# A change to a kernel

A Trainium2 kernel in raw Bass. Each change is traced through the code before it is run; then its result is given, and at the end why.

## The inputs

From the reference program:

~~~python
kernel_name = 'mk_vit_tower_cls_d1_tok_img768_r4_37ea9d'
~~~

The reference program's inputs, by name, type and shape:

~~~text
x: float32 [8, 3, 128, 128]
cls_tok: float32 [1, 1, 192]
L0_tok_patch_w: float32 [192, 3, 16, 16]
L0_tok_patch_b: float32 [192]
L0_tok_ln_g: float32 [192]
L0_tok_ln_b: float32 [192]
L0_tok_qkv_w: float32 [192, 576]
L0_tok_qkv_b: float32 [576]
L0_tok_proj_w: float32 [192, 192]
L0_tok_proj_b: float32 [192]
L0_tok_ff1_w: float32 [192, 768]
L0_tok_ff1_b: float32 [768]
L0_tok_ff2_w: float32 [768, 192]
L0_tok_ff2_b: float32 [192]
L0_attn_qkv_w: float32 [576, 192]
L0_attn_proj_w: float32 [192, 192]
L0_attn_proj_b: float32 [192]
L0_attn_rand_matrix: float32 [12, 16, 32]
L0_ffn_norm1_w: float32 [192]
L0_ffn_norm1_b: float32 [192]
L0_ffn_qkv_w: float32 [576, 192]
L0_ffn_qkv_b: float32 [576]
L0_ffn_proj_w: float32 [192, 192]
L0_ffn_proj_b: float32 [192]
L0_ffn_norm2_w: float32 [192]
L0_ffn_norm2_b: float32 [192]
L0_ffn_w_gate: float32 [192, 8]
L0_ffn_W1: float32 [8, 192, 768]
L0_ffn_b1: float32 [8, 768]
L0_ffn_W2: float32 [8, 768, 192]
L0_ffn_b2: float32 [8, 192]
~~~

## The kernel

This version passes the check below. Parts that the changes do not touch are left out, as marked.

~~~python
from contextlib import ExitStack
import numpy as np
import concourse.bass as bass
from concourse import mybir
F32 = mybir.dt.float32
F32R = mybir.dt.float32r
ALU = mybir.AluOpType
ACT = mybir.ActivationFunctionType
AXX = mybir.AxisListType.X
IMAGES = 8
PATCHES = 64
TOKENS = PATCHES + 1
D = 192
CH = 96
KC = D // CH
HEADS = 12
HD = D // HEADS
# ... lines 18 to 23 stand in the diff
GROUPS = 2
GI = IMAGES // GROUPS
ALL = IMAGES * TOKENS
NG = GI * TOKENS
GATE_ROWS = 104
GATE_TILES = ALL // GATE_ROWS
EPS = 1e-5
DENOM_EPS = 1e-12
# ... lines 32 to 40 stand in the diff
    with ctx:
        def sem(name):
# ... lines 43 to 48 left out
        def place(name, shape, at, dt=F32):
            return nc.alloc_sbuf_tensor_at(name, shape, dt, offset=at)
# ... lines 51 to 57 stand in the diff
        mean_w = own("mean_w", [CH, CH])
        cols96 = own("cols96", [CH, 2 * len(COLS96)])
        cols128 = own("cols128", [128, sum(w for _, w in COLS128)])
        w_gate = own("w_gate", [CH, KC, EXPERTS])
        b2 = own("b2", [EXPERTS, D])
        proj_b_eff = own("proj_b_eff", [CH, 2, KC])
        eps_col = own("eps_col", [CH, 1])
        eps_eps_col = own("eps_eps_col", [CH, 1])
# ... lines 66 to 77 stand in the diff
        nrm = own("nrm", [CH, KC, ALL])
        at_xc = reserve(4 * KC * ALL)
        at_sq = reserve(4 * KC * ALL)
        at_z = reserve(4 * KC * ALL)
        xc = place("xc", [CH, KC, ALL], at_xc)
# ... lines 83 to 88 left out
        ffo = nrm
        x1 = xp
        at_s1 = reserve(4 * (2 * KC * HIDDEN + 2 * FC * D))
        tok_off = [at_s1]
        def tok_place(name, shape):
            t = place(name, shape, tok_off[0])
            tok_off[0] += 4 * int(np.prod(shape[1:]))
# ... lines 96 to 108 stand in the diff
        at_u = reserve(4 * 4 * FC * ALL)
# ... lines 110 to 116 stand in the diff
        eprob = place("eprob", [TOKENS, HEADS, TOKENS], at_u + 3136)
        probT = place("probT", [TOKENS, HEADS, TOKENS], at_u + 6272)
        fq = place("fq", [128, HC, ALL], at_u + 4 * FC * ALL)
        fk = place("fk", [128, HC, ALL], at_u + 4 * FC * ALL + 4 * HC * ALL)
        flin = place("flin", [128, 2, NG], at_u + 4 * FC * ALL + 8 * HC * ALL)
        hg = place("hg", [128, FC, ALL], at_u)
        hh = place("hh", [128, FC, ALL], at_u + 4 * FC * ALL, F32R)
        hl = place("hl", [128, FC, ALL], at_u + 4 * 2 * FC * ALL, F32R)
        q_img = own("q_img", [128, HC, TOKENS])
        x_img = own("x_img", [CH, KC, TOKENS])
        vpad = own("vpad", [TOKENS, HEADS, PAD])
        rowmax = own("rowmax", [TOKENS, HEADS])
        den = own("den", [128, HC, TOKENS])
        rden = own("rden", [128, HC, TOKENS])
        lden = own("lden", [128, HC, TOKENS])
        kfeat = own("kfeat", [TOKENS, HC * 128])
        kvbd = own("kvbd", [128, HC, 128])
        w1f = own("w1f", [CH, KC, HIDDEN])
        w2f = own("w2f", [128, FC, D])
        n1, n2 = 4 * KC * HIDDEN, 4 * FC * D
# ... lines 137 to 154 left out
        ps = ctx.enter_context(nc.psum_tensor("ps", [128, 8, 512], F32))
# ... lines 156 to 165 left out
        loaded = {name: sem(f"loaded_{name}") for name, _ in loads}
# ... lines 167 to 176 left out
        ln_log = sem("ln_log")
# ... lines 178 to 186 left out
        ff2_taken = sem("ff2_taken")
        cls_set = sem("cls_set")
        q_ready = sem("q_ready")
        q_taken = sem("q_taken")
        k_ready = sem("k_ready")
        k_taken = sem("k_taken")
        q_copied = sem("q_copied")
        x_copied = sem("x_copied")
        s_ready = sem("s_ready")
        max_ready = sem("max_ready")
        sub_done = sem("sub_done")
        exp_done = sem("exp_done")
        pt_ready = sem("pt_ready")
        pt_taken = sem("pt_taken")
        v_ready = sem("v_ready")
# ... lines 202 to 206 left out
        o_done = sem("o_done")
        pbe_ready = sem("pbe_ready")
        pbe_done = sem("pbe_done")
        proj_ready = sem("proj_ready")
        proj_taken = sem("proj_taken")
        f_ready = sem("f_ready")
        f_lin = sem("f_lin")
        f_done = sem("f_done")
        qf_ready = sem("qf_ready")
        qf_done = sem("qf_done")
        kl_ready = sem("kl_ready")
# ... lines 218 to 221 left out
        perf_vready = sem("perf_vready")
# ... lines 223 to 226 left out
        perf_odone = sem("perf_odone")
# ... lines 228 to 245 left out
        e1_gelu = sem("e1_gelu")
# ... lines 247 to 255 left out
        def cols(g, tokens):
            return slice(g * GI * tokens, (g + 1) * GI * tokens)
        def mean_bank(n, g):
            return 4 * (n % 2) + 2 * g
        def var_bank(n, g):
# ... lines 261 to 269 stand in the diff
                k = slice(2 * i, 2 * i + 2)
                sp.dma_start(patch_w[:, k], dram["patch_w"][:, k]).then_inc(loaded[f"patch_w{i}"], 16)
# ... lines 272 to 299 left out
            for g in range(GROUPS):
                sp.wait_ge(out_ready, g + 1)
                sp.dma_start(out[:, :, cols(g, TOKENS)], outbuf[:, :, cols(g, TOKENS)]).then_inc(stored, 16)
# ... lines 303 to 314 stand in the diff
                one(0)
                rest()
                with pool.Fori(1, IMAGES) as b:
                    one(b)
            def lo1(s, u):
                pool.wait_ge(w1_hi, u + 1)
                nc.gpsimd.tensor_tensor(w1l[s][:], w1f[:], w1h[s][:].bitcast(F32), ALU.subtract).then_inc(w1_lo, 1)
# ... lines 322 to 340 stand in the diff
                nc.gpsimd.tensor_tensor(xl[:, :, c], nrm[:, :, c], xh[:, :, c].bitcast(F32),
                                        ALU.subtract).then_inc(xl_ready, 1)
# ... lines 343 to 352 left out
        def _(act):
# ... lines 354 to 359 left out
            def twice_scale(n, T, g):
                c = cols(g, T)
                act.wait_ge(ln_var, GROUPS * n + g + 1)
                nc.scalar.activation(rstd2[:, c], ps[0:CH, var_bank(n, g), 0:GI * T], ACT.Ln,
                                     scale=1.0 + EPS, bias=eps_eps_col[:, 0:1]).then_inc(twice_log, 1)
                act.wait_ge(twice_log, g + 1)
                nc.scalar.activation(rstd2[:, c], rstd2[:, c], ACT.Exp, scale=-0.5).then_inc(twice_rstd, 1)
            def scale(n, T, g):
                c, v = cols(g, T), GROUPS * n + g + 1
                act.wait_ge(ln_var, v)
                nc.scalar.activation(rstd[:, c], ps[0:CH, var_bank(n, g), 0:GI * T], ACT.Ln,
                                     bias=eps_col[:, 0:1]).then_inc(ln_log, 1)
                act.wait_ge(ln_log, v)
                nc.scalar.activation(rstd[:, c], rstd[:, c], ACT.Exp, scale=-0.5).then_inc(ln_rstd, 1)
            def gelus(f):
                for g in range(GROUPS):
                    for m in range(FC):
                        t = (f * GROUPS + g) * FC + m
                        act.wait_ge(ff1_ready, t + 1)
                        nc.scalar.activation(hid[:, m, cols(g, PATCHES)], ps[:, FF1_0 + t % 4, 0:GI * PATCHES],
# ... lines 380 to 390 stand in the diff
                    act.wait_ge(sub_done, n + 1)
                    act.wait_ge(pt_ready, n)
                    nc.scalar.activation(eprob[0:T, :, 0:T], prob[0:T, :, 0:T], ACT.Exp,
                                         scale=SCALE).then_inc(exp_done, 1)
                def take_v(b):
                    n = IMAGES * a + b
                    act.wait_ge(v_ready, n + 1)
                    nc.scalar.copy(vpad[0:T, :, 0:HD],
                                   ps[0:T, VB, 0:D].rearrange("p (h d) -> p h d", d=HD)).then_inc(v_taken, 1)
                def take_pt(b):
                    n = IMAGES * a + b
                    act.wait_ge(pt_ready, n + 1)
                    half = HEADS // 2
                    for j in range(2):
                        last = nc.scalar.copy(
                            probT[0:T, half * j:half * (j + 1), 0:T],
                            ps[0:T, PT0 + j, 0:half * T].rearrange("p (h t) -> p h t", t=T))
                    last.then_inc(pt_taken, 1)
                def reciprocal(b):
                    n = IMAGES * a + b
                    act.wait_ge(den_ready, n + 1)
                    nc.scalar.activation(lden[:, :, 0:T], den[:, :, 0:T], ACT.Ln).then_inc(den_log, 1)
                    act.wait_ge(den_log, n + 1)
                    nc.scalar.activation(rden[:, :, 0:T], lden[:, :, 0:T], ACT.Exp,
                                         scale=-1.0).then_inc(rden_ready, 1)
                exp(0)
                take_v(0)
                take_pt(0)
                with act.Fori(1, IMAGES) as b:
                    exp(b)
                    reciprocal(b - 1)
                    take_v(b)
                    take_pt(b)
                reciprocal(IMAGES - 1)
# ... lines 425 to 438 left out
                scale(0, PATCHES, g)
# ... lines 440 to 446 stand in the diff
            act.wait_ge(w1_loaded, 16)
            nc.scalar.copy(w1h[0][:], w1f[:]).then_inc(w1_hi, 1)
            def feature_input(t):
                act.wait_ge(f_ready, t + 1)
                if t >= 2:
                    act.wait_ge(f_done, t - 1)
                nc.scalar.activation(flin[:, t % 2, :], ps[:, t % 4, 0:NG], ACT.Identity,
                                     scale=col("feat_mul", 0), bias=col("feat_add", 0)).then_inc(f_lin, 1)
# ... lines 455 to 476 left out
            def key_features(b):
                act.wait_ge(kl_ready, b + 1)
                nc.scalar.activation(kfeat[:], ps[0:TOKENS, KLB, 0:HC * 128], ACT.Exp).then_inc(kf_done, 1)
                act.wait_ge(perf_vready, b + 1)
# ... lines 481 to 487 left out
            take_kv(IMAGES - 1)
# ... lines 489 to 491 left out
            squares(2, TOKENS, 1)
# ... lines 493 to 499 stand in the diff
                scale(3, TOKENS, g)
# ... lines 501 to 512 left out
            def gelu(u, m):
# ... lines 514 to 522 stand in the diff
                        rounded(u - 1, m)
# ... lines 524 to 533 left out
            for m in range(FC):
                if m >= FC - 2:
                    act.wait_ge(hidden_read, EXPERTS // 2 - 1 + m - (FC - 2))
                rounded(EXPERTS - 1, m)
        @block.vector
        def _(dve):
            def centre_tokens(n, T, src, g):
                dve.wait_ge(ln_mean, GROUPS * n + g + 1)
                mean = ps[0:CH, mean_bank(n, g), 0:GI * T].unsqueeze(1).to_broadcast([CH, KC, GI * T])
                c = cols(g, T)
                nc.vector.tensor_tensor(xc[:, :, c], src[:, :, c], mean, ALU.subtract).then_inc(ln_xc, 1)
            def scale_tokens(n, T, g, dst=z, by=rstd, ready=ln_rstd, turn=None):
                dve.wait_ge(ready, GROUPS * n + g + 1 if turn is None else turn)
                dve.wait_ge(ln_xc, GROUPS * n + g + 1)
                c = cols(g, T)
                nc.vector.tensor_tensor(dst[:, :, c], xc[:, :, c], by[:, c].unsqueeze(1).to_broadcast(
                    [CH, KC, GI * T]), ALU.mult).then_inc(ln_z, 1)
            def affine(n, g, w, b, dst, done):
                dve.wait_ge(ln_z, GROUPS * n + g + 1)
                for c in range(KC):
                    last = nc.vector.tensor_scalar(dst[:, c, cols(g, TOKENS)], z[:, c, cols(g, TOKENS)],
                                                   vec(w, c), vec(b, c), ALU.mult, ALU.add)
# ... lines 556 to 584 stand in the diff
                    dve.wait_ge(o_ready, n1)
                    o = ps[:, OB, 0:HC * T].rearrange("p (c t) -> p c t", t=T)
                    nc.vector.stream_shuffle(den[:, :, 0:T], o, shuffle).then_inc(den_ready, 1)
# ... lines 588 to 598 stand in the diff
            def take_proj(p, T, g, m, fn):
                dve.wait_ge(proj_ready, 4 * p + 2 * g + m + 1)
# ... lines 601 to 608 stand in the diff
            nc.vector.memset(eps_eps_col[:], EPS * EPS)
# ... lines 610 to 633 left out
            def take_ff2(f, g, m, fn):
                dve.wait_ge(ff2_ready, 4 * f + 2 * g + m + 1)
                fn(g, m, cols(g, PATCHES), ps[0:CH, 2 * g + m, 0:GI * PATCHES]).then_inc(ff2_taken, 1)
            for g in range(GROUPS):
                for m in range(KC):
# ... lines 639 to 653 stand in the diff
            nc.vector.tensor_copy(h_img[:, :, :, 0],
                                  vec("cls").unsqueeze(2).to_broadcast([CH, KC, IMAGES])).then_inc(cls_set, 1)
            def take_tokens(g, m):
                take_ff2(1, g, m, lambda g, m, c, p: nc.vector.scalar_tensor_tensor(
                    h_img[:, m, GI * g:GI * (g + 1), 1:TOKENS], p.rearrange("p (b t) -> p b t", t=PATCHES),
                    vec("tok_ff2_b", m), x1[:, m, c].rearrange("p (b t) -> p b t", t=PATCHES),
                    ALU.add, ALU.add))
            def feature(t):
# ... lines 662 to 664 left out
                nc.vector.tensor_tensor(dst[:, c % HC, cols(g, TOKENS)], flin[:, t % 2, :],
                                        ps[:, t % 4, 0:NG], ALU.mult).then_inc(f_done, 1)
# ... lines 667 to 678 left out
            def normalise(n):
                dve.wait_ge(consts_set, 4)
                dve.wait_ge(perf_oready, n)
                o = ps[:, POB, 0:HC * TOKENS].rearrange("p (c t) -> p c t", t=TOKENS)
                nc.vector.stream_shuffle(den[:], o, shuffle).then_inc(perf_den, 1)
                dve.wait_ge(perf_den, n)
                nc.vector.tensor_scalar(rden[:], den[:], DENOM_EPS, None, ALU.max).then_inc(clamp_done, 1)
                dve.wait_ge(clamp_done, n)
                nc.vector.reciprocal(lden[:], rden[:]).then_inc(perf_rden, 1)
                dve.wait_ge(perf_rden, n)
                nc.vector.tensor_tensor(oT[:, :, bass.ds((n - 1) * TOKENS, TOKENS)], o, lden[:],
                                        ALU.mult).then_inc(perf_odone, 1)
            def take_perf_proj(g, m):
                take_proj(1, TOKENS, g, m, lambda m, c, p: nc.vector.scalar_tensor_tensor(
                    h[:, m, c], p, vec("perf_proj_b", m), h[:, m, c], ALU.add, ALU.add))
            with dve.Fori(1, IMAGES) as n:
# ... lines 695 to 720 stand in the diff
                affine(3, g, "n2_w", "n2_b", nrm, aff)
                affine(3, g, "n2_w", "n2_b", xh, xh_ready)
                if g == 0:
                    centre_tokens(3, TOKENS, xp, 1)
            nc.vector.tensor_tensor(h[:], h[:], xp[:], ALU.add).then_inc(base_ready, 1)
            steps = [0]
            def step(ins):
                steps[0] += 1
                ins.then_inc(gchain, 1)
                dve.wait_ge(gchain, steps[0])
# ... lines 731 to 756 left out
            nc.vector.tensor_copy(gates_T[:, n:ALL], ps[0:EE, 6, 0:GATE_ROWS]).then_inc(gt_taken, 1)
            for g in range(GROUPS):
                dve.wait_ge(g0_ready, g + 1)
                nc.vector.tensor_copy(gate_b[0][:, cols(g, TOKENS)], ps[:, 4 + 3 * g, 0:NG]).then_inc(g0_taken, 1)
            def gate(t, m, s):
                dve.wait_ge(e1_gelu, t + 1)
                nc.vector.tensor_tensor(gh[m % 2][:], hg[:, m, :], gate_b[s][:], ALU.mult).then_inc(gated, 1)
            def iteration(u, s, turn, last=False):
                for m in range(FC):
# ... lines 766 to 770 left out
                    elif not last:
                        dve.wait_ge(g_loaded[1 - s], 16 * (turn + 1))
# ... lines 773 to 791 left out
        def _(pe):
            def product(dst, pairs):
                for i, (lhsT, rhs) in enumerate(pairs):
                    last = nc.tensor.matmul(dst, lhsT, rhs, start=i == 0, stop=i == len(pairs) - 1)
                return last
            def means(n, T, src, g):
                product(ps[0:CH, mean_bank(n, g), 0:GI * T],
                        [(mean_w[:], src[:, k, cols(g, T)]) for k in range(KC)]).then_inc(ln_mean, 1)
            def variances(n, T, g):
# ... lines 801 to 813 stand in the diff
                variances(n, T, 1)
            def feed_forward(f, src, wait_src):
# ... lines 816 to 824 left out
            def ff2_tile(f, g, m):
                pe.wait_ge(ff1_gelu, (f * GROUPS + g + 1) * FC)
                product(ps[0:CH, 2 * g + m, 0:GI * PATCHES],
                        [(ff2_w[:, k, m * CH:(m + 1) * CH], hid[:, k, cols(g, PATCHES)])
# ... lines 829 to 846 stand in the diff
                pe.wait_ge(x_copied, IMAGES * k + b + 1)
                if not (isinstance(b, int) and before + b == 0):
# ... lines 849 to 864 stand in the diff
                    if not (isinstance(n, int) and n == 0):
                        pe.wait_ge(v_taken, n)
                    product(ps[0:T, VB, 0:D],
                            [(x_img[:, c, 0:T], wv[blk][:, c, :]) for c in range(KC)]).then_inc(v_ready, 1)
                def transposes(n):
                    have("ident")
                    pe.wait_ge(exp_done, n + 1)
# ... lines 872 to 878 left out
                def output_free(n1):
                    if not (isinstance(n1, int) and n1 == 1):
                        pe.wait_ge(o_done, n1 - 1)
                def weigh(n1):
# ... lines 883 to 885 left out
                    for i in range(HEADS):
                        c, j = divmod(i, HPC)
# ... lines 888 to 910 stand in the diff
                output_free(first + IMAGES)
                weigh(first + IMAGES)
            def project(p, blk, T, g, m):
                product(ps[0:CH, proj_bank(p, g, m), 0:GI * T],
                        [(wo[blk][:, c, m * CH:(m + 1) * CH], oT[:, c, cols(g, T)])
                         for c in range(HC)]).then_inc(proj_ready, 1)
# ... lines 917 to 939 left out
            for g in range(GROUPS):
                for m in range(KC):
                    ff2_tile(0, g, m)
# ... lines 943 to 951 stand in the diff
            feed_forward(1, x1, lambda g: pe.wait_ge(proj_taken, 2 * (g + 1)))
            ff2_tile(1, 0, 0)
            ff2_tile(1, 0, 1)
            have("perf_wq", "perf_wk", "rand_w", "perf_wv", "perf_wo")
            def feature_product(t):
                g, c = divmod(t, 2 * HC)
                if t >= 4:
                    pe.wait_ge(f_done, t - 3)
                w = wq["perf"] if c < HC else wk["perf"]
                o = (c % HC) * 128
                product(ps[:, t % 4, 0:NG], [(w[:, k, o:o + 128], nrm[:, k, cols(g, TOKENS)])
                                             for k in range(KC)]).then_inc(f_ready, 1)
            def first_features():
                pe.wait_ge(ln_z, GROUPS + 1)
# ... lines 966 to 972 stand in the diff
                feature_product(t)
            for g in range(GROUPS):
                pe.wait_ge(f_done, 2 * HC * g + HC)
                for c in range(HC):
# ... lines 977 to 979 left out
                    product(ps[:, 4 + t % 2, 0:NG],
                            [(rand_w[:, c, :], fq[:, c, cols(g, TOKENS)])]).then_inc(qf_ready, 1)
            def key_logits(b):
                pe.wait_ge(q_copied, IMAGES + b + 1)
# ... lines 984 to 987 left out
                last.then_inc(kl_ready, 1)
# ... lines 989 to 997 left out
            def perf_out(b):
                pe.wait_ge(kv_taken, b + 1)
                if not (isinstance(b, int) and b == 0):
                    pe.wait_ge(perf_odone, b)
# ... lines 1002 to 1005 left out
            pe.wait_ge(f_done, 2 * GROUPS * HC)
# ... lines 1007 to 1018 left out
            pe.wait_ge(perf_odone, GI)
            project(1, "perf", TOKENS, 0, 0)
            project(1, "perf", TOKENS, 0, 1)
            perf_out(IMAGES - 1)
            have("ffn_wq", "ffn_wk", "ffn_wv", "ffn_wo", "w_gate", "b2")
# ... lines 1024 to 1039 stand in the diff
                                   [(nrm[:, k, t * GATE_ROWS:(t + 1) * GATE_ROWS], w_gate[:, k, :])
                                    for k in range(KC)])
                return last
# ... lines 1043 to 1050 stand in the diff
                pe.wait_ge(gchain, 13)
                for t in range(GATE_TILES):
                    bank, o = (5, t * GATE_ROWS) if t < 4 else (6, 0)
                    last = nc.tensor.transpose(ps[0:EXPERTS, bank, o:o + GATE_ROWS], gates[:, t, :],
# ... lines 1055 to 1067 left out
            def first_layer(u, s, m):
                t = FC * u + m
                if not (isinstance(t, int) and t < 2):
                    pe.wait_ge(e1_gelu, t - 1)
# ... lines 1072 to 1119 left out
            second_layer(EXPERTS - 2, 0, FC - 1).then_inc(hidden_read, 1)
            pe.wait_ge(w2_lo, EXPERTS)
            for m in range(FC):
                second_layer(EXPERTS - 1, 1, m, last_expert=True)
def positions():
# ... lines 1125 to 1127 left out
    table = np.zeros((PATCHES, D), np.float32)
    table[:, 0::2] = np.sin(angle)
    table[:, 1::2] = np.cos(angle)
    return table
# ... lines 1132 to 1143 stand in the diff
        return rows(out.reshape(HEADS * PAD, D), 128)
    def pad_vec(v):
        out = np.zeros((HEADS, PAD), np.float32)
        out[:, :HD] = v.reshape(HEADS, HD)
        return out.reshape(HC, 128).T
    o = {}
    x = a["x"].reshape(IMAGES, 3, 8, 16, 8, 16)
    o["patches"] = rows(x.transpose(1, 3, 5, 0, 2, 4).reshape(HIDDEN, IMAGES * PATCHES), 128)
    o["patch_w"] = rows(a["L0_tok_patch_w"].reshape(D, HIDDEN).T, 128)
    o["ff1_w"] = rows(a["L0_tok_ff1_w"], CH)
    o["ff2_w"] = rows(a["L0_tok_ff2_w"], 128)
# ... lines 1155 to 1162 stand in the diff
    for i in range(HEADS):
        c, j = divmod(i, HPC)
        r[c, j, :HD, j] = a["L0_attn_rand_matrix"][i]
        r[c, j, HD:, j] = 1.0
# ... lines 1167 to 1169 left out
    o["w1"] = a["L0_ffn_W1"].reshape(EXPERTS, KC, CH, HIDDEN).transpose(0, 2, 1, 3)
    o["w2"] = a["L0_ffn_W2"].reshape(EXPERTS, FC, 128, D).transpose(0, 2, 1, 3)
    v96 = {"patch_b": a["L0_tok_patch_b"], "tok_ln_g": a["L0_tok_ln_g"], "tok_ln_b": a["L0_tok_ln_b"],
           "tok_ff2_b": a["L0_tok_ff2_b"], "tok_proj_b": a["L0_tok_proj_b"],
# ... lines 1174 to 1179 stand in the diff
            "b1": a["L0_ffn_b1"].reshape(EXPERTS * FC, 128).T,
# ... lines 1181 to 1192 stand in the diff
    o["mean_w"] = np.full((CH, CH), 1.0 / D, np.float32)
    return {k: np.ascontiguousarray(v, dtype=np.float32) for k, v in o.items()}
# ... lines 1195 to 1206 left out
~~~

## The check

Each version is built for the chip and then run in the instruction-level simulator with its race detector on. The run must end, and the outputs must be finite and agree with the reference within bounds. A version can fail by a data race, a semaphore race, a deadlock, NaN or inf, wrong values, a read of memory that it has not written, or a refusal by the build. The simulator fills memory that was never written with NaN and refuses most reads of bytes that still belong to an earlier tile.

## Change 1, to the kernel above

~~~diff
--- before.py
+++ after.py
@@ -18,6 +18,7 @@
 PAD = 32
 HPC = 128 // PAD
 HC = HEADS // HPC
+HQ = HEADS // KC
 HIDDEN = 768
 FC = HIDDEN // 128
 EXPERTS = 8
@@ -32,9 +33,8 @@
 FEATURES = 2 * HD
 SCALE = float(HD) ** -0.5
 COLS96 = ["patch_b", "tok_ln_g", "tok_ln_b", "tok_ff2_b", "tok_proj_b", "perf_proj_b",
-          "n1_w", "n1_b", "ffn_proj_b", "n2_w", "n2_b", "cls"]
-COLS128 = [("tok_ff1_b", FC), ("tok_q_b", HC), ("tok_k_b", HC), ("tok_v_b", HC),
-           ("ffn_q_b", HC), ("ffn_k_b", HC), ("ffn_v_b", HC), ("b1", EXPERTS * FC),
+          "n1_w", "n1_b", "ffn_proj_b", "n2_w", "n2_b", "cls", "tok_q_b", "tok_k_b", "ffn_q_b", "ffn_k_b"]
+COLS128 = [("tok_ff1_b", FC), ("tok_v_b", HC), ("ffn_v_b", HC), ("b1", EXPERTS * FC),
            ("feat_add", 1), ("feat_mul", 1)]
 def build_tower(nc, dram, out):
     ctx = ExitStack()
@@ -51,7 +51,7 @@
         def own(name, shape, dt=F32):
             return place(name, shape, reserve(4 * int(np.prod(shape[1:]))), dt)
         ident = own("ident", [128, 128])
-        headmask = own("headmask", [128, HPC])
+        headmask = own("headmask", [CH, HQ])
         earlier = own("earlier", [128, EXPERTS, EXPERTS])
         pos = own("pos", [CH, KC, PATCHES])
         pos_b = own("pos_b", [CH, KC, PATCHES])
@@ -66,12 +66,11 @@
         def vec(name, c=None):
             i = 2 * COLS96.index(name)
             return cols96[:, i:i + KC] if c is None else cols96[:, i + c:i + c + 1]
+        def place128(name):
+            return sum(w for _, w in COLS128[:[n for n, _ in COLS128].index(name)])
         def col(name, j):
-            i = 0
-            for n, w in COLS128:
-                if n == name:
-                    return cols128[:, i + j:i + j + 1]
-                i += w
+            i = place128(name) + j
+            return cols128[:, i:i + 1]
         h = own("h", [CH, KC, ALL])
         x2 = own("x2", [CH, KC, ALL])
         xp = own("xp", [CH, KC, ALL])
@@ -96,13 +95,14 @@
             return t
         ff1_w = tok_place("ff1_w", [CH, KC, HIDDEN])
         ff2_w = tok_place("ff2_w", [128, FC, D])
-        wq = {"tok": tok_place("tok_wq", [CH, KC, HC * 128])}
-        wk = {"tok": tok_place("tok_wk", [CH, KC, HC * 128])}
+        wq = {"tok": tok_place("tok_wq", [CH, KC, D])}
+        wk = {"tok": tok_place("tok_wk", [CH, KC, D])}
         wv = {"tok": tok_place("tok_wv", [CH, KC, D])}
         wo = {"tok": tok_place("tok_wo", [128, HC, D])}
         for blk in ("perf", "ffn"):
-            wq[blk] = own(f"{blk}_wq", [CH, KC, HC * 128])
-            wk[blk] = own(f"{blk}_wk", [CH, KC, HC * 128])
+            width = HC * 128 if blk == "perf" else D
+            wq[blk] = own(f"{blk}_wq", [CH, KC, width])
+            wk[blk] = own(f"{blk}_wk", [CH, KC, width])
             wv[blk] = own(f"{blk}_wv", [CH, KC, D])
             wo[blk] = own(f"{blk}_wo", [128, HC, D])
         rand_w = own("rand_w", [128, HC, 128])
@@ -110,7 +110,8 @@
         patches = place("patches", [128, FC, IMAGES * PATCHES], at_u + 4 * FC * ALL)
         patch_w = place("patch_w", [128, FC, D], at_u + 4 * 2 * FC * ALL)
         hid = place("hid", [128, FC, IMAGES * PATCHES], at_u)
-        kbd = place("kbd", [128, HC, HPC, ALL], at_u + 4 * FC * ALL)
+        kbd = place("kbd", [CH, KC, HQ, ALL], at_u + 4 * FC * ALL)
+        qS = place("qS", [CH, KC, ALL], at_u + 4 * 3 * FC * ALL)
         qT = place("qT", [128, HC, ALL], at_u + 4 * 3 * FC * ALL)
         oT = place("oT", [128, HC, ALL], at_u + 4 * 3 * FC * ALL + 4 * HC * ALL)
         prob = place("prob", [TOKENS, HEADS, TOKENS], at_u)
@@ -261,9 +262,8 @@
             return 4 * (n % 2) + 2 * g + 1
         def proj_bank(p, g, m):
             return 4 * (p % 2) + 2 * g + m
-        PATCH0, FF1_0, Q0, K0, PT0, VB, OB = 4, 4, 4, 6, 3, 5, 6
+        PATCH0, FF1_0, Q0, K0, PT0, VB, OB = 4, 4, 4, 6, 4, 6, 7
         KLB, PVB, KVB, POB = 0, 1, 2, 3
-        BIASB, BIASC = 3, 510
         @block.sync
         def _(sp):
             for i in range(PS):
@@ -303,12 +303,12 @@
             sp.wait_ge(stored, 16 * GROUPS)
         @block.gpsimd
         def _(pool):
-            def copies(T, q_src, x_src, q_read, x_read, before, rest):
+            def copies(T, q_dst, q_src, x_src, q_read, x_read, before, rest):
                 def one(b):
                     n = before + b
                     if not (isinstance(n, int) and n == 0):
                         pool.wait_ge(q_read, n)
-                    nc.gpsimd.tensor_copy(q_img[:, :, 0:T], q_src[:, :, bass.ds(b * T, T)]).then_inc(q_copied, 1)
+                    nc.gpsimd.tensor_copy(q_dst[:, :, 0:T], q_src[:, :, bass.ds(b * T, T)]).then_inc(q_copied, 1)
                     if not (isinstance(n, int) and n == 0):
                         pool.wait_ge(x_read, n)
                     nc.gpsimd.tensor_copy(x_img[:, :, 0:T], x_src[:, :, bass.ds(b * T, T)]).then_inc(x_copied, 1)
@@ -322,19 +322,21 @@
             def lo2(s, u):
                 pool.wait_ge(w2_hi, u + 1)
                 nc.gpsimd.tensor_tensor(w2l[s][:], w2f[:], w2h[s][:].bitcast(F32), ALU.subtract).then_inc(w2_lo, 1)
-            pool.wait_ge(q_taken, HC)
-            copies(PATCHES, qT, ffo, s_ready, v_ready, 0, lambda: pool.wait_ge(q_taken, GROUPS * HC))
+            q_half = q_img[0:CH, 0:KC, :]
+            pool.wait_ge(q_taken, KC)
+            copies(PATCHES, q_half, qS, ffo, s_ready, v_ready, 0, lambda: pool.wait_ge(q_taken, GROUPS * KC))
             lo1(0, 0)
             pool.wait_ge(f_done, 2 * HC)
-            copies(TOKENS, fk, nrm, kl_ready, perf_vready, 0, lambda: pool.wait_ge(f_done, 2 * GROUPS * HC))
+            copies(TOKENS, q_img[:], fk, nrm, kl_ready, perf_vready, 0, lambda: pool.wait_ge(f_done, 2 * GROUPS * HC))
             for g in range(GROUPS):
                 c = cols(g, TOKENS)
                 pool.wait_ge(ln_rstd, 2 * GROUPS + g + 1)
                 nc.gpsimd.tensor_tensor(x2[:, :, c], xc[:, :, c],
                                         rstd[:, c].unsqueeze(1).to_broadcast([CH, KC, NG]),
                                         ALU.mult).then_inc(x2_ready, 1)
-            pool.wait_ge(q_taken, GROUPS * HC + HC)
-            copies(TOKENS, qT, nrm, s_ready, v_ready, IMAGES, lambda: pool.wait_ge(q_taken, 2 * GROUPS * HC))
+            pool.wait_ge(q_taken, GROUPS * KC + KC)
+            copies(TOKENS, q_half, qS, nrm, s_ready, v_ready, IMAGES,
+                   lambda: pool.wait_ge(q_taken, 2 * GROUPS * KC))
             for g in range(GROUPS):
                 c = cols(g, TOKENS)
                 pool.wait_ge(xh_ready, g + 1)
@@ -380,11 +382,11 @@
                                              ACT.Gelu_apprx_tanh, bias=col("tok_ff1_b", m)).then_inc(ff1_gelu, 1)
             def take_q(a, T, bias, tiles):
                 for i in tiles:
-                    g, c = divmod(i, HC)
-                    t = a * GROUPS * HC + i
+                    g, c = divmod(i, KC)
+                    t = a * GROUPS * KC + i
                     act.wait_ge(q_ready, t + 1)
-                    nc.scalar.activation(qT[:, c, cols(g, T)], ps[:, Q0 + t % 2, 0:GI * T], ACT.Identity,
-                                         bias=col(bias, c)).then_inc(q_taken, 1)
+                    nc.scalar.activation(qS[:, c, cols(g, T)], ps[0:CH, Q0 + t % 2, 0:GI * T], ACT.Identity,
+                                         bias=vec(bias, c)).then_inc(q_taken, 1)
             def attention(a, T):
                 def exp(b):
                     n = IMAGES * a + b
@@ -440,7 +442,7 @@
             act.wait_ge(loaded["cols128"], 16)
             gelus(0)
             exp_and_log()
-            take_q(0, PATCHES, "tok_q_b", range(GROUPS * HC))
+            take_q(0, PATCHES, "tok_q_b", range(GROUPS * KC))
             attention(0, PATCHES)
             gelus(1)
             exp_and_log()
@@ -493,7 +495,7 @@
             take_q(1, TOKENS, "ffn_q_b", [0])
             twice_scale(2, TOKENS, 1)
             scale(2, TOKENS, 1)
-            take_q(1, TOKENS, "ffn_q_b", range(1, GROUPS * HC))
+            take_q(1, TOKENS, "ffn_q_b", range(1, GROUPS * KC))
             attention(1, TOKENS)
             for g in range(GROUPS):
                 squares(3, TOKENS, g)
@@ -514,9 +516,8 @@
                 t = FC * u + m
                 act.wait_ge(e1_ready, t + 1)
                 p = 2 * (m % 2)
-                first = sum(w for _, w in COLS128[:7])
                 nc.scalar.activation(hg[:, m, :].rearrange("p (g t) -> p g t", g=GROUPS), ps[:, p:p + 2, 0:NG],
-                                     ACT.Gelu, bias=cols128[:, bass.ds(first + t, 1)]).then_inc(e1_gelu, 1)
+                                     ACT.Gelu, bias=cols128[:, bass.ds(place128("b1") + t, 1)]).then_inc(e1_gelu, 1)
             def iteration(u, s, first=False, last=False):
                 for m in range(FC):
                     if not first:
@@ -556,29 +557,30 @@
                 last.then_inc(done, 1)
             def take_k(a, T, bias, tiles):
                 for i in tiles:
-                    g, c = divmod(i, HC)
-                    t = a * GROUPS * HC + i
+                    g, c = divmod(i, KC)
+                    t = a * GROUPS * KC + i
                     dve.wait_ge(k_ready, t + 1)
                     nc.vector.scalar_tensor_tensor(
                         kbd[:, c, :, cols(g, T)],
-                        ps[:, K0 + t % 2, 0:GI * T].unsqueeze(1).to_broadcast([128, HPC, GI * T]),
-                        col(bias, c),
-                        headmask[:].unsqueeze(2).to_broadcast([128, HPC, GI * T]),
+                        ps[0:CH, K0 + t % 2, 0:GI * T].unsqueeze(1).to_broadcast([CH, HQ, GI * T]),
+                        vec(bias, c),
+                        headmask[:].unsqueeze(2).to_broadcast([CH, HQ, GI * T]),
                         ALU.add, ALU.mult).then_inc(k_taken, 1)
             shuffle = [HD + i % HD for i in range(PAD)]
-            def attention(a, T, between):
+            def attention(a, T, bias, between):
                 first = IMAGES * a
-                def centre(n):
+                def centre(n, half):
                     dve.wait_ge(s_ready, n + 1)
-                    sc = ps[0:T, 0:HC, 0:HPC * T].rearrange("p c (h t) -> p c h t", t=T)
-                    nc.vector.tensor_reduce(rowmax[0:T, :].rearrange("p (c h) -> p c h", c=HC), sc,
+                    sc = ps[0:T, 2 * half:2 * half + KC, 0:HQ * T].rearrange("p c (h t) -> p c h t", t=T)
+                    nc.vector.tensor_reduce(rowmax[0:T, :].rearrange("p (c h) -> p c h", c=KC), sc,
                                             AXX, ALU.max).then_inc(max_ready, 1)
                     dve.wait_ge(max_ready, n + 1)
-                    dve.wait_ge(exp_done, n)
-                    m = rowmax[0:T, :].rearrange("p (c h) -> p c h", c=HC).unsqueeze(3).to_broadcast(
-                        [T, HC, HPC, T])
+                    if not (isinstance(n, int) and n == 0):
+                        dve.wait_ge(exp_done, n)
+                    m = rowmax[0:T, :].rearrange("p (c h) -> p c h", c=KC).unsqueeze(3).to_broadcast(
+                        [T, KC, HQ, T])
                     nc.vector.tensor_tensor(
-                        prob[0:T, :, 0:T].rearrange("p (c h) t -> p c h t", c=HC), sc, m,
+                        prob[0:T, :, 0:T].rearrange("p (c h) t -> p c h t", c=KC), sc, m,
                         ALU.subtract).then_inc(sub_done, 1)
                 def normalise(n1):
                     dve.wait_ge(consts_set, 4)
@@ -588,11 +590,14 @@
                     dve.wait_ge(rden_ready, n1)
                     nc.vector.tensor_tensor(oT[:, :, bass.ds((n1 - first - 1) * T, T)], o, rden[:, :, 0:T],
                                             ALU.mult).then_inc(o_done, 1)
-                centre(first)
-                centre(first + 1)
-                with dve.Fori(first + 1, first + IMAGES - 1) as n:
-                    centre(n + 1)
+                centre(first, 0)
+                bias()
+                centre(first + 1, 1)
+                with dve.Fori(first + 1, first + IMAGES - 1, 2) as n:
+                    centre(n + 1, 0)
                     normalise(n)
+                    centre(n + 2, 1)
+                    normalise(n + 1)
                 normalise(first + IMAGES - 1)
                 between()
                 normalise(first + IMAGES)
@@ -601,8 +606,7 @@
                 fn(m, cols(g, T), ps[0:CH, proj_bank(p, g, m), 0:GI * T]).then_inc(proj_taken, 1)
             def proj_bias(i, name):
                 dve.wait_ge(pbe_ready, i + 1)
-                nc.vector.tensor_tensor(proj_b_eff[:, i, :], ps[0:CH, BIASB, BIASC:BIASC + KC],
-                                        vec(name),
+                nc.vector.tensor_tensor(proj_b_eff[:, i, :], ps[0:CH, OB, 0:KC], vec(name),
                                         ALU.add).then_inc(pbe_done, 1)
                 dve.wait_ge(pbe_done, i + 1)
             nc.vector.memset(vpad[:], 1.0).then_inc(consts_set, 1)
@@ -639,15 +643,14 @@
                     take_ff2(0, g, m, lambda g, m, c, p: nc.vector.tensor_scalar(
                         ffo[:, m, c], p, vec("tok_ff2_b", m), None, ALU.add))
             dve.wait_ge(loaded["headmask"], 16)
-            take_k(0, PATCHES, "tok_k_b", range(GROUPS * HC))
-            proj_bias(0, "tok_proj_b")
+            take_k(0, PATCHES, "tok_k_b", range(GROUPS * KC))
             def take_tok_proj(g, m):
                 take_proj(0, PATCHES, g, m, lambda m, c, p: nc.vector.scalar_tensor_tensor(
                     x1[:, m, c], p, proj_b_eff[:, 0, m:m + 1], id0[:, m, c], ALU.add, ALU.add))
             def first_half(take):
                 take(0, 0)
                 take(0, 1)
-            attention(0, PATCHES, lambda: first_half(take_tok_proj))
+            attention(0, PATCHES, lambda: proj_bias(0, "tok_proj_b"), lambda: first_half(take_tok_proj))
             take_tok_proj(1, 0)
             take_tok_proj(1, 1)
             h_img = h[:].rearrange("p k (b t) -> p k b t", t=TOKENS)
@@ -695,26 +698,25 @@
                 normalise(n)
             first_half(take_perf_proj)
             normalise(IMAGES)
-            take_perf_proj(1, 0)
             def scale_twice(g):
                 scale_tokens(2, TOKENS, g, z, rstd2, twice_rstd, g + 1)
                 affine(2, g, "n1_w", "n1_b", nrm, aff)
             centre_tokens(2, TOKENS, h, 0)
+            take_perf_proj(1, 0)
             take_perf_proj(1, 1)
             scale_twice(0)
             centre_tokens(2, TOKENS, h, 1)
             take_k(1, TOKENS, "ffn_k_b", [0])
             scale_twice(1)
-            take_k(1, TOKENS, "ffn_k_b", range(1, GROUPS * HC))
-            proj_bias(1, "ffn_proj_b")
+            take_k(1, TOKENS, "ffn_k_b", range(1, GROUPS * KC))
             def take_ffn_proj(g, m):
                 if g == m == 0:
                     dve.wait_ge(x2_ready, GROUPS)
                 take_proj(2, TOKENS, g, m, lambda m, c, p: nc.vector.scalar_tensor_tensor(
                     xp[:, m, c], p, proj_b_eff[:, 1, m:m + 1], x2[:, m, c], ALU.add, ALU.add))
-            attention(1, TOKENS, lambda: first_half(take_ffn_proj))
+            attention(1, TOKENS, lambda: proj_bias(1, "ffn_proj_b"), lambda: first_half(take_ffn_proj))
+            centre_tokens(3, TOKENS, xp, 0)
             take_ffn_proj(1, 0)
-            centre_tokens(3, TOKENS, xp, 0)
             take_ffn_proj(1, 1)
             for g in range(GROUPS):
                 scale_tokens(3, TOKENS, g)
@@ -801,13 +803,21 @@
                 pe.wait_ge(ln_sq, GROUPS * n + g + 1)
                 product(ps[0:CH, var_bank(n, g), 0:GI * T],
                         [(mean_w[:], sq[:, k, cols(g, T)]) for k in range(KC)]).then_inc(ln_var, 1)
-            def then_layernorm(n, T, src, tile, taken, turn, filler=None):
-                tile(1, 0)
-                pe.wait_ge(taken, turn[0])
-                means(n, T, src, 0)
-                tile(1, 1)
-                variances(n, T, 0)
-                pe.wait_ge(taken, turn[1])
+            def then_layernorm(n, T, src, tile, taken, turns, early=False, filler=None):
+                def first_means():
+                    pe.wait_ge(taken, turns[0])
+                    means(n, T, src, 0)
+                if early:
+                    first_means()
+                    tile(1, 0)
+                    variances(n, T, 0)
+                    tile(1, 1)
+                else:
+                    tile(1, 0)
+                    first_means()
+                    tile(1, 1)
+                    variances(n, T, 0)
+                pe.wait_ge(taken, turns[1])
                 means(n, T, src, 1)
                 if filler:
                     filler()
@@ -829,18 +839,18 @@
                          for k in range(FC)]).then_inc(ff2_ready, 1)
             def queries_keys(a, blk, T, src, tiles):
                 for i in tiles:
-                    g, c = divmod(i, HC)
-                    t = a * GROUPS * HC + i
-                    if t % (GROUPS * HC) >= 2:
+                    g, c = divmod(i, KC)
+                    t = a * GROUPS * KC + i
+                    if i >= 2:
                         pe.wait_ge(q_taken, t - 1)
                         pe.wait_ge(k_taken, t - 1)
                     for w, bank, done in ((wq, Q0 + t % 2, q_ready), (wk, K0 + t % 2, k_ready)):
-                        product(ps[:, bank, 0:GI * T],
-                                [(w[blk][:, k, c * 128:(c + 1) * 128], src[:, k, cols(g, T)])
+                        product(ps[0:CH, bank, 0:GI * T],
+                                [(w[blk][:, k, c * CH:(c + 1) * CH], src[:, k, cols(g, T)])
                                  for k in range(KC)]).then_inc(done, 1)
             def value_bias(blk, name):
                 for m in range(KC):
-                    last = product(ps[0:CH, BIASB, BIASC + m:BIASC + m + 1],
+                    last = product(ps[0:CH, OB, m:m + 1],
                                    [(wo[blk][:, c, m * CH:(m + 1) * CH], col(name, c)) for c in range(HC)])
                 last.then_inc(pbe_ready, 1)
             def values(b, k, T, blk, bank, taken, before, done):
@@ -849,16 +859,17 @@
                     pe.wait_ge(taken, before + b)
                 product(ps[0:T, bank, 0:D],
                         [(x_img[:, c, 0:T], wv[blk][:, c, :]) for c in range(KC)]).then_inc(done, 1)
-            def attention(a, k, T, blk):
+            def attention(a, k, T, blk, bias_name):
                 first = IMAGES * a
-                def scores(n):
+                def scores(n, half):
                     pe.wait_ge(q_copied, n + IMAGES * (k - a) + 1)
-                    if not (isinstance(n, int) and n == 0):
-                        pe.wait_ge(sub_done, n)
-                    for c in range(HC):
+                    if not (isinstance(n, int) and n < first + 2):
+                        pe.wait_ge(sub_done, n - 1)
+                    for c in range(KC):
                         last = nc.tensor.matmul(
-                            ps[0:T, c, 0:HPC * T].rearrange("p (h t) -> p h t", t=T),
-                            q_img[:, c, 0:T], kbd[:, c, :, bass.ds((n - first) * T, T)], start=True, stop=True)
+                            ps[0:T, 2 * half + c, 0:HQ * T].rearrange("p (h t) -> p h t", t=T),
+                            q_img[0:CH, c, 0:T], kbd[:, c, :, bass.ds((n - first) * T, T)],
+                            start=True, stop=True)
                     last.then_inc(s_ready, 1)
                 def vals(n):
                     pe.wait_ge(x_copied, n + IMAGES * (k - a) + 1)
@@ -888,23 +899,27 @@
                         last = nc.tensor.matmul(ps[PAD * j:PAD * (j + 1), OB, c * T:(c + 1) * T],
                                                 vpad[0:T, i, :], probT[0:T, i, 0:T], start=True, stop=True)
                     last.then_inc(o_ready, 1)
-                def step(n, last=False):
+                def step(n, half, last=False):
                     if not last:
-                        scores(n + 1)
+                        scores(n + 1, half)
                     output_free(n)
                     vals(n)
                     weigh(n)
                     transposes(n)
-                pe.wait_ge(k_taken, GROUPS * HC * a + HC)
-                scores(first)
-                pe.wait_ge(k_taken, GROUPS * HC * (a + 1))
-                scores(first + 1)
+                pe.wait_ge(k_taken, KC * (GROUPS * a + 1))
+                scores(first, 0)
+                pe.wait_ge(k_taken, KC * GROUPS * (a + 1))
+                value_bias(blk, bias_name)
+                scores(first + 1, 1)
                 vals(first)
                 transposes(first)
-                step(first + 1)
-                with pe.Fori(first + 2, first + IMAGES - 1) as n:
-                    step(n)
-                step(first + IMAGES - 1, last=True)
+                pe.wait_ge(pbe_done, a + 1)
+                step(first + 1, 0)
+                with pe.Fori(first + 2, first + IMAGES - 2, 2) as n:
+                    step(n, 1)
+                    step(n + 1, 0)
+                step(first + IMAGES - 2, 1)
+                step(first + IMAGES - 1, 0, last=True)
                 pe.wait_ge(o_done, first + GI)
                 project(k, blk, T, 0, 0)
                 project(k, blk, T, 0, 1)
@@ -943,9 +958,8 @@
             have("tok_wq", "tok_wk", "tok_wv", "tok_wo", "ident", "cols128")
             for g in range(GROUPS):
                 pe.wait_ge(ff2_taken, 2 * (g + 1))
-                queries_keys(0, "tok", PATCHES, ffo, range(HC * g, HC * (g + 1)))
-            value_bias("tok", "tok_v_b")
-            attention(0, 0, PATCHES, "tok")
+                queries_keys(0, "tok", PATCHES, ffo, range(KC * g, KC * (g + 1)))
+            attention(0, 0, PATCHES, "tok", "tok_v_b")
             pe.wait_ge(o_done, IMAGES)
             project(0, "tok", PATCHES, 1, 0)
             project(0, "tok", PATCHES, 1, 1)
@@ -966,7 +980,8 @@
                 feature_product(0)
                 feature_product(1)
             pe.wait_ge(cls_set, 1)
-            then_layernorm(1, TOKENS, h, lambda g, m: ff2_tile(1, g, m), ff2_taken, (6, 8), first_features)
+            then_layernorm(1, TOKENS, h, lambda g, m: ff2_tile(1, g, m), ff2_taken, (6, 8),
+                           filler=first_features)
             for t in range(2, 2 * GROUPS * HC):
                 if t == 2 * HC:
                     pe.wait_ge(ln_z, 2 * GROUPS)
@@ -1024,16 +1039,15 @@
             def first_queries_keys():
                 pe.wait_ge(aff, 1)
                 queries_keys(1, "ffn", TOKENS, nrm, [0])
-            pe.wait_ge(perf_odone, IMAGES)
-            then_layernorm(2, TOKENS, h, lambda g, m: project(1, "perf", TOKENS, g, m), proj_taken,
-                           (6, 8), first_queries_keys)
-            queries_keys(1, "ffn", TOKENS, nrm, range(1, HC))
+            def last_perf_proj(g, m):
+                pe.wait_ge(perf_odone, IMAGES)
+                project(1, "perf", TOKENS, g, m)
+            then_layernorm(2, TOKENS, h, last_perf_proj, proj_taken, (6, 8), early=True,
+                           filler=first_queries_keys)
+            queries_keys(1, "ffn", TOKENS, nrm, range(1, KC))
             pe.wait_ge(aff, GROUPS)
-            queries_keys(1, "ffn", TOKENS, nrm, range(HC, GROUPS * HC))
-            pe.wait_ge(ln_log, 3 * GROUPS)
-            value_bias("ffn", "ffn_v_b")
-            attention(1, 2, TOKENS, "ffn")
-            pe.wait_ge(o_done, 2 * IMAGES)
+            queries_keys(1, "ffn", TOKENS, nrm, range(KC, GROUPS * KC))
+            attention(1, 2, TOKENS, "ffn", "ffn_v_b")
             def logits(tiles):
                 for t in tiles:
                     last = product(ps[0:GATE_ROWS, 4, t * EXPERTS:(t + 1) * EXPERTS],
@@ -1043,8 +1057,11 @@
             def first_logits():
                 pe.wait_ge(aff, GROUPS + 1)
                 logits(range(NG // GATE_ROWS))
-            then_layernorm(3, TOKENS, xp, lambda g, m: project(2, "ffn", TOKENS, g, m), proj_taken,
-                           (10, 12), first_logits)
+            def last_ffn_proj(g, m):
+                pe.wait_ge(o_done, 2 * IMAGES)
+                project(2, "ffn", TOKENS, g, m)
+            then_layernorm(3, TOKENS, xp, last_ffn_proj, proj_taken, (10, 12), early=True,
+                           filler=first_logits)
             pe.wait_ge(aff, 2 * GROUPS)
             logits(range(NG // GATE_ROWS, GATE_TILES)).then_inc(gl_ready, 1)
             def gates_by_expert():
@@ -1132,12 +1149,9 @@
 def layout(a):
     def rows(w, part):
         return w.reshape(-1, part, w.shape[-1]).transpose(1, 0, 2)
-    def pad_cols(w, twice=False):
-        out = np.zeros((D, HEADS, PAD), np.float32)
-        out[:, :, :HD] = w.reshape(D, HEADS, HD)
-        if twice:
-            out[:, :, HD:] = w.reshape(D, HEADS, HD)
-        return rows(out.reshape(D, HEADS * PAD), CH)
+    def twice(w):
+        w = w.reshape(D, HEADS, HD)
+        return rows(np.concatenate([w, w], axis=2).reshape(D, HEADS * PAD), CH)
     def pad_rows(w):
         out = np.zeros((HEADS, PAD, D), np.float32)
         out[:, :HD] = w.reshape(HEADS, HD, D)
@@ -1155,8 +1169,9 @@
     for blk, w, p in (("tok", a["L0_tok_qkv_w"], a["L0_tok_proj_w"]),
                       ("perf", a["L0_attn_qkv_w"].T, a["L0_attn_proj_w"].T),
                       ("ffn", a["L0_ffn_qkv_w"].T, a["L0_ffn_proj_w"].T)):
-        o[f"{blk}_wq"] = pad_cols(w[:, 0:D], blk == "perf")
-        o[f"{blk}_wk"] = pad_cols(w[:, D:2 * D], blk == "perf")
+        cut = twice if blk == "perf" else (lambda m: rows(m, CH))
+        o[f"{blk}_wq"] = cut(w[:, 0:D])
+        o[f"{blk}_wk"] = cut(w[:, D:2 * D])
         o[f"{blk}_wv"] = rows(w[:, 2 * D:3 * D], CH)
         o[f"{blk}_wo"] = pad_rows(p)
     r = np.zeros((HC, HPC, PAD, HPC, FEATURES), np.float32)
@@ -1174,6 +1189,8 @@
            "perf_proj_b": a["L0_attn_proj_b"], "n1_w": a["L0_ffn_norm1_w"], "n1_b": a["L0_ffn_norm1_b"],
            "ffn_proj_b": a["L0_ffn_proj_b"], "n2_w": a["L0_ffn_norm2_w"], "n2_b": a["L0_ffn_norm2_b"],
            "cls": a["cls_tok"]}
+    for blk, bias in (("tok", a["L0_tok_qkv_b"]), ("ffn", a["L0_ffn_qkv_b"])):
+        v96[f"{blk}_q_b"], v96[f"{blk}_k_b"] = bias[0:D], bias[D:2 * D]
     o["cols96"] = np.concatenate([v96[n].reshape(KC, CH).T for n in COLS96], axis=1)
     upper = (np.arange(128) % PAD >= HD)[:, None]
     v128 = {"tok_ff1_b": a["L0_tok_ff1_b"].reshape(FC, 128).T,
@@ -1181,12 +1198,11 @@
             "feat_add": np.where(upper, 0.0, SCALE ** 0.5).astype(np.float32),
             "feat_mul": np.where(upper, -0.5 * SCALE, 0.0).astype(np.float32)}
     for blk, bias in (("tok", a["L0_tok_qkv_b"]), ("ffn", a["L0_ffn_qkv_b"])):
-        for i, n in enumerate("qkv"):
-            v128[f"{blk}_{n}_b"] = pad_vec(bias[i * D:(i + 1) * D])
+        v128[f"{blk}_v_b"] = pad_vec(bias[2 * D:])
     o["cols128"] = np.concatenate([v128[n] for n, _ in COLS128], axis=1)
-    head = np.arange(128) // PAD
+    head = np.arange(CH) // HD
     o["ident"] = np.eye(128, dtype=np.float32)
-    o["headmask"] = (head[:, None] == np.arange(HPC)[None, :]).astype(np.float32)
+    o["headmask"] = (head[:, None] == np.arange(HQ)[None, :]).astype(np.float32)
     e = np.arange(EXPERTS)
     o["earlier"] = np.broadcast_to((e[None, :] < e[:, None]).astype(np.float32), (128, EXPERTS, EXPERTS))
     o["pos"] = rows(positions().T, CH)
~~~

### Trace

1. Hunks in order.
- Constants: HQ = 6. The q and k biases of tok and ffn move from cols128 to cols96.
- headmask becomes [96, 6]; `place128` computes the offsets in cols128.
- wq/wk for tok and ffn become [96, 2, 192]. kbd becomes [96, 2, 6, 520]; qS is new, at qT's address.
- Banks: PT0 3→4, VB 5→6, OB 6→7; BIASB is removed.
- Pool: `copies` takes q_dst; the q_taken counts use KC.
- ACT: take_q uses KC tiles and `vec`; gelu's bias offset changes.
- DVE: take_k, and attention with two score halves and a bias callback; proj_bias reads OB; the perf and ffn projection takes are reordered against centre_tokens.
- PE: then_layernorm gains `early`; queries_keys, value_bias and attention change (Fori step 2, a pbe_done wait); the `ln_log` wait is removed and the o_done and perf_odone waits move.
- Host: layout of weights, biases and headmask.

2. Does the new head split compute the same product? HD = 16, so 96 partitions hold exactly 6 heads. `rows(w[:, 0:D], CH)` gives [96, 2, 192], and the slice `c * CH:(c + 1) * CH` yields channels of heads 6c..6c+5. headmask is `arange(96)//16 == arange(6)`. Score column (c, h) is head 6c+h, which matches `"p (c h) t -> p c h t", c=KC` on prob. Bias: `v96[n].reshape(KC, CH).T` puts channel c·96+p at column c. The values agree with the natural order. For perf, `twice` places w in both 16-halves of each 32-wide head, as `pad_cols(w, True)` did.

3. Sizes. kbd is 4·2·6·520 = 24960 bytes from at_u+12480, ending at at_u+37440, exactly where qS starts. qS takes 4160 bytes, below oT at +6240. One score matmul has 6·65 = 390 columns, inside a 512-column bank, with K = 96. The weights shrink. cols128 offset: b1 sits at 6+3+3 = 12, and `place128("b1")` gives 12.

4. Does ACT read cols96 before it is loaded? take_q now uses `vec(bias, c)`, and the printed ACT line waits only for cols128. q_ready comes from PE, after `pe.wait_ge(ff2_taken, 2 * (g + 1))`. ff2_taken comes from DVE instructions that themselves read `vec("tok_ff2_b", m)`. The load is therefore ordered before q_ready transitively, given DVE's own wait, which stands in omitted lines of the base.

5. q_taken/k_taken counts. Block 0 has t = 0..3 and block 1 has t = 4..7. At i = 2, a = 1, t = 6: the wait is for 5, which is tile 4, the last user of bank 4/6. Pool waits 2, 4, 6, 8, with totals 4 and 8. PE waits k_taken 2 then 4, and 6 then 8. All are reachable.

6. Score banks. PE: scores(0,0) banks 0-1, scores(1,1) banks 2-3, step(1,0)→scores(2,0) waits sub_done 1, so image 0 has been read. The Fori at n = 2, 4 runs scores(3,1), (4,0), (5,1), (6,0); then step(6,1)→scores(7,1) waits sub_done 6, image 5 read. DVE: centre(0,0), centre(1,1); Fori n = 1, 3, 5 gives centre 2,3 / 4,5 / 6,7 with halves 0,1; normalise 1..6, then 7 and 8. Halves match on both sides, and for a = 1 first = 8 is even too.

7. Bias in OB. value_bias writes bank 7, columns 0 and 1, after k_taken reaches all four, so K bank 7 has been read. The two groups in one bank are complete in turn, so the second start flag clears only bits; the Trainium skill's PSUM page says the data stays. DVE runs centre(first), then bias() waits pbe_ready; PE issues value_bias before scores(first+1), so no cycle. `pe.wait_ge(pbe_done, a + 1)` precedes the first weigh, which overwrites OB.

8. Other moved banks. PT0 4-5 were Q banks: transposes waits exp_done, and exp follows every take_q on ACT's queue, strict FIFO by the Trainium skill's page on TensorE. VB 6 was a K bank: k_taken is waited in full. For the feed-forward after block 0, which uses banks 4-7, PE has waited o_done 8, which covers OB; the reads of PT and VB fed that output.

9. What did the removed `pe.wait_ge(ln_log, 3 * GROUPS)` guard? It guarded banks 1 and 3, the variances of layernorm 2. scores(8,0) waits q_copied 8+8+1 = 17, which Pool gives after q_taken 6, that is ACT tile i = 1. On ACT that tile comes after `scale(2, TOKENS, 1)`. Both variance banks are therefore read before any score write. Mean banks 0 and 2 are read by DVE centre_tokens, before take_k's last increments and so before k_taken 8; bank 0 alone is needed for scores(8,0), and centre(2,0) precedes k_taken 6.

10. Early layernorm 2. means writes bank 0 (KLB) at proj_taken 6. perf_out(7) came earlier on PE after kv_taken 8, and key features feed that product, so bank 0 has been read; PVB bank 1 likewise through the values. var_bank(2,1) is 3 (POB), and PE has passed `perf_odone >= 8` by then. Deadlock? DVE: takes 5 and 6, normalise(8), centre (ln_mean 5), take 7. PE: means, wait perf_odone 8, project, variances (needs squares, which needs that centre), project, then waits 8. Everything advances. h group 0 is complete at 6, and group 1 columns are disjoint. The filler writes banks 4 and 6 after proj_taken 8.

11. Early layernorm 3. means writes bank 4 at proj_taken 10; bank 4 was PT, read by take_pt(7). weigh(16), already issued, consumes probT; its pt wait lies in omitted lines 883-885, unchanged by the diff. Bank 5 is the same, and bank 6 follows v. Bank 7 receives variances(3,1) only after `last_ffn_proj` waits o_done 16. Projections use banks 0-3, whose scores were read before exp_done 16. DVE runs normalise(16), centre (ln_mean 7), takes 11 and 12, which matches PE. xc group 0 is overwritten only after x2_ready 2, waited in the first take.

12. q_img reuse. Pool's q_half copy n waits s_ready n. At n = 8 the previous reader is key_logits(7); q_taken 6 derives from PE work queued after it. The full `q_img[:]` for perf is written for all 128 partitions and 3 chunks. prob and rowmax keep their guards; the wait dropped at n = 0 was for zero.

13. Operand rules: take_k has one PSUM tensor input and one SBUF tensor, both starting at partition 0. Pool touches only SBUF. The two-bank 4-D reduce keeps its number of dimensions. The third argument of `Fori` as a step cannot be confirmed from printed lines.

14. Weighing: no fault was met. The riskiest access is scores(first) in the ffn block over the variance banks without the ln_log wait; `pool.wait_ge(q_taken, GROUPS * KC + KC)` together with ACT's order closes it. Next is the early means in bank 4, which rests on the omitted pt_taken wait. The forecast is a pass, with residual risk in aliasing inside omitted lines.

Verdict before the run: it passes the check (chance of passing: 82 in 100).

### Result

The version failed with a data race.

~~~text
RaceCondition: Single-core race (core 0)
WRITE(rowmax_105) without proper synchronization with prior op READ(rowmax_105) which is DVE instruction #28, but this WRITE is only synchronized with DVE instructions through #27.
Prior Instruction I-938 : DVE TensorTensor wait:S[exp_done]>=1 out=[dt.float32@prob_93_set:[[780, 64], [65, 12], [1, 64]]] in=[dt.float32@ps_set+1024:[[4096, 64], [512, 2], [1, 384]], dt.float32@rowmax_105_set:[[12, 64], [1, 12], [0, 64]]] op=AluOpType.subtract  update:S[sub_done]++1
Current Instruction I-947 : DVE TensorReduce wait:S[s_ready]>=R[DVE_tmp_944] out=[dt.float32@rowmax_105_set:[[12, 64], [1, 12]]] in=[dt.float32@ps_set:[[4096, 64], [512, 2], [64, 6], [1, 64]]] op=AluOpType.max axis=AxisListType.X  update:S[max_ready]++1
~~~

## Trying a fix

The message pairs a subtract waiting on exp_done>=1 and reading ps_set+1024, so image 1 in half 1, with a later tensor_reduce on half 0 whose s_ready count is a register: `centre(n + 1, 0)` at n = 1, image 2. The reduce overwrites `rowmax` while DVE #28 may still read it. Formerly `scores(n)` waited `sub_done` n, so `s_ready` n + 1 also covered the preceding subtract. The changed `pe.wait_ge(sub_done, n - 1)` suits the two score halves but leaves that subtract out, and `rowmax` has one copy. The exp_done wait stands behind the reduce, too late. DVE must wait `sub_done` n before reducing image n. Doing it in `centre` keeps PE one image ahead, which restoring the old PE wait would not.

~~~diff
--- before.py
+++ after.py
@@ -572,4 +572,6 @@
                 def centre(n, half):
                     dve.wait_ge(s_ready, n + 1)
+                    if not (isinstance(n, int) and n == 0):
+                        dve.wait_ge(sub_done, n)
                     sc = ps[0:T, 2 * half:2 * half + KC, 0:HQ * T].rearrange("p c (h t) -> p c h t", t=T)
                     nc.vector.tensor_reduce(rowmax[0:T, :].rearrange("p (c h) -> p c h", c=KC), sc,
~~~

Before image n exactly n subtracts have been issued on DVE, so the new wait is reachable in both blocks and orders every rowmax read before the next reduce. It adds no increment and no memory. `prob` keeps its exp_done guard and `den` is followed by the rden_ready wait. The remaining risk is a second fault behind the first, in the moved banks or the early layernorms, since the run stopped in the first attention loop. Chance of passing: 84 in 100.

The patched version passed the check.

The run confirms that the added order is enough in both attention blocks; the patched version was not run on a chip. The patch cures the fault and keeps the two score halves, giving up only overlap of a reduce with the preceding subtract. "DVE must wait `sub_done` n" is too strong: the `pbe_done` and `rden_ready` waits already cover the other images, so one wait on `sub_done` before the DVE loop would likely do.

## Why change 1 failed

The checker does not take DVE's queue order as ordering a write behind an earlier read; a semaphore wait that covers the reader, or an explicit drain, is needed. Before the change PE's `sub_done` wait gave it by way of `s_ready`. Harm on a chip is unclear: the Trainium skill's VectorE page measures stale same-engine read-after-write, and says a next op that is not held starts earlier, while this pair is a write after a read.

The trace in hindsight. Step 12 went wrong: "prob and rowmax keep their guards". It was asserted without naming the `rowmax` guard. `exp_done` >= n does guard `prob`, but it stands after the reduce. Step 6 traced the loosened `sub_done` wait, but only for the score banks.

Walking DVE's neighbours would have shown the gap. Between images 0 and 1, `bias()` waits `pbe_done`, which covers the earlier subtract. Inside the loop, `normalise` waits `rden_ready`, fed by a shuffle issued after the last subtract. Only `centre(first + 1, 1)` followed directly by the loop's first `centre(n + 1, 0)` has nothing between. The ffn block had the same gap, which the failing run did not reach; the patched version closes it with the same line. The bank, byte and count sums of steps 3, 5 and 6 hold on recount. The trace named no second fault, and the patched version's run showed none.

To carry over. When double-buffering one resource loosens a semaphore wait by one turn, list every other single buffer that the old wait protected through another engine, here `rowmax`, and recheck each pair of accesses to it, including pairs on one engine and the pair across loop entry.
